# A change to a kernel

A Trainium2 kernel in raw Bass. Each change is traced through the code before it is run; then its result is given, and at the end why.

## The inputs

The reference program's inputs, by name, type and shape:

~~~text
x: float32 [4, 512, 512]
ctx_512: float32 [4, 512, 128]
L0_xattn_W0: float32 [8, 128, 64]
L0_xattn_a_self0: float32 [8, 64]
L0_xattn_a_neigh0: float32 [8, 64]
L0_xattn_b0: float32 [8, 64]
L0_xattn_W1: float32 [8, 512, 64]
L0_xattn_a_self1: float32 [8, 64]
L0_xattn_a_neigh1: float32 [8, 64]
L0_xattn_b1: float32 [8, 64]
L0_ffn_gate_w: float32 [64, 512]
L0_ffn_gate_up_proj: float32 [64, 512, 384]
L0_ffn_down_proj: float32 [64, 192, 512]
L0_ffn_shared_gate_w: float32 [384, 512]
L0_ffn_shared_up_w: float32 [384, 512]
L0_ffn_shared_down_w: float32 [512, 384]
~~~

## The kernel

This version passes the check below. Parts that the changes do not touch are left out, as marked.

~~~python
from contextlib import ExitStack
import concourse.bass as bass
import concourse.mybir as mybir
F32 = mybir.dt.float32
U32 = mybir.dt.uint32
I32 = mybir.dt.int32
F16 = mybir.dt.float16
ALU = mybir.AluOpType
ACT = mybir.ActivationFunctionType
AX_X = mybir.AxisListType.X
P = 128
B, N, D = 4, 512, 512
FIN, H, O = 128, 8, 64
T = B * N
NT = T // P
TB = N // P
KC = D // P
E, TOPK, CAP = 64, 6, 128
I = 192
IH = I // 2
SI = 2 * I
SC = SI // P
ROW = D + E
# ... lines 24 to 33 stand in the diff
EG = E // 8
ROUND = 12582912.0
FORCE_GENERAL = False
def due(value):
# ... lines 38 to 44 left out
def allocate(nc, ctx, k):
    def sb(name, shape, dt=F32):
        return ctx.enter_context(nc.sbuf_tensor(name, shape, dt))
    k.x = sb("x", [P, NT, D])
    k.ident = sb("ident", [P, P])
    k.ones = sb("ones", [P, P])
    k.flag = sb("flag", [1, 1], I32)
    k.gateT = sb("gateT", [P, KC, E])
    k.upT = sb("upT", [P, KC, 2 * SI])
    k.downT = sb("downT", [P, SC, D])
    k.mhalf = sb("mhalf", [P, NT])
# ... lines 56 to 61 left out
    k.pick_a = sb("pick_a", [P, (2 * SLO - 1) * SHI], F16)
    k.pick_z = sb("pick_z", [P, (2 * SLO - 1) * SHI], F16)
# ... lines 64 to 67 left out
def main_block(nc, k, a):
    with ExitStack() as ctx:
        def sb(name, shape, dt=F32):
            return ctx.enter_context(nc.sbuf_tensor(name, shape, dt))
        def sem(name):
            return ctx.enter_context(nc.semaphore(name))
# ... lines 74 to 86 left out
        sumsq = sb("sumsq", [P, NT])
        gap = sb("gap", [P, NT])
        rowstat = sb("rowstat", [P, 2])
        small = sb("small", [H, 5, O])
        bounds = sb("bounds", [H, 8])
# ... lines 92 to 98 left out
        table = sb("table", [P, E], U32)
        token_of = sb("token_of", [P, E])
        spare = sb("spare", [P, E])
        spare2 = sb("spare2", [P, E])
# ... lines 103 to 106 left out
        with ExitStack() as first:
# ... lines 108 to 123 left out
            cross = at("cross", [P, EG, SLO, 8], F16)
# ... lines 125 to 156 left out
        y = sb("y", [P, YB, D])
        shid = [shid0, shid1]
        nodes_in = [sem(f"nodes_in{b}") for b in range(B)]
        x_in = [sem(f"x_in{b}") for b in range(B)]
        w0_in, b0_in, small_in, w1_in, b1_in, raw_in = (sem(s) for s in ("w0_in", "b0_in", "small_in", "w1_in", "b1_in", "raw_in"))
        consts, vch, pch = sem("consts"), sem("vch"), sem("pch")
        node_ready, top_ready, ix_ready = (sem(s) for s in ("node_ready", "top_ready", "ix_ready"))
        node2_in = [sem(f"node2_in{j}") for j in range(2)]
        node_stored = [sem(f"node_stored{b}") for b in range(B)]
        feat_out = [sem(f"feat_out{t}") for t in range(TB)]
        picked_in = [sem(f"picked_in{t}") for t in range(TB)]
        turn_done, turn_sb = sem("turn_done"), sem("turn_sb")
        l1_done, l1_exp, h1_ready = (sem(s) for s in ("l1_done", "l1_exp", "h1_ready"))
        l2_done, s2_ready, l2_exp, z2_ready, x2_ready = (sem(s) for s in ("l2_done", "s2_ready", "l2_exp", "z2_ready", "x2_ready"))
        absw_done, colsum_done, colsum_read = (sem(s) for s in ("absw_done", "colsum_done", "colsum_read"))
        abs_small, abs_nodes, squared, sq_ready, sq_rstd = (
            sem(s) for s in ("abs_small", "abs_nodes", "squared", "sq_ready", "sq_rstd"))
        stats_ready, stats_done = sem("stats_ready"), sem("stats_done")
        var_ready, rstd_ready, xn_ready = (sem(s) for s in ("var_ready", "rstd_ready", "xn_ready"))
        rows_out = [sem(f"rows_out{j}") for j in range(2)]
        wts_out = [sem(f"wts_out{j}") for j in range(2)]
        logits, below_ready, exp_done, rsum_ready, wts_full = (
            sem(s) for s in ("logits", "below_ready", "exp_done", "rsum_ready", "wts_full"))
        sel_ready, seen_ready, pos_done, lo_ready, onehot_ready, tbl_done = (
            sem(s) for s in ("sel_ready", "seen_ready", "pos_done", "lo_ready", "onehot_ready", "tbl_done"))
        resthot_ready, resttbl_done, cross2_ready, spare_done = (
            sem(s) for s in ("resthot_ready", "resttbl_done", "cross2_ready", "spare_done"))
        cross_ready, fin_done, table_ready = (sem(s) for s in ("cross_ready", "fin_done", "table_ready"))
        sup_done, sg_ready, shid_ready, sdn_done, x3_ready = (
            sem(s) for s in ("sup_done", "sg_ready", "shid_ready", "sdn_done", "x3_ready"))
        w_in = [sem(f"ew_in{u}") for u in range(U)]
        g_in = [sem(f"eg_in{u}") for u in range(GX)]
# ... lines 189 to 202 stand in the diff
        GT, GU, HT, DN = bank[5:7], (bank[0], bank[7]), bank[3], bank[4]
        wt = []
        for c in range(KC):
            wt.append(([gate_raw[:, :].rearrange("e (p c) -> e c p", c=KC)[:, c, :]], E, k.gateT[:, c, :]))
        for c in range(KC):
            for g in range(2):
                wt.append(([raw[:, g * SC + s, :].rearrange("q (p c) -> q c p", c=KC)[:, c, :] for s in range(SC)],
                           P, k.upT[:, c, g * SI:(g + 1) * SI]))
        for s in range(SC):
# ... lines 212 to 218 stand in the diff
                order.append(("nodes", n // TB + 2))
            order += [("wt", j) for j in wt_of(n)]
# ... lines 221 to 234 stand in the diff
        def earlier(e):
            return sum(lane(d) == lane(e) for d in range(e))
        in_lane = [sum(lane(e) == j for e in range(E)) for j in range(2)]
# ... lines 238 to 245 stand in the diff
        with nc.Block() as block:
            @block.sync
            def _(sp):
# ... lines 249 to 262 left out
                def clear(n):
                    if n == 0:
                        sp.wait_ge(zeroed, 1)
                    sp.dma_start(sums[n % 2][n // 2 * 2 * P:(n // 2 + 1) * 2 * P, :].rearrange("(p t) d -> p t d", t=2),
                                 shid0[:, 0:2, :]).then_inc(sums_clear, 16)
# ... lines 268 to 273 left out
                def load_expert(e):
                    u = e % U
# ... lines 276 to 281 left out
                sp.dma_start(w0[:].rearrange("f (h o) -> f h o", h=H),
# ... lines 283 to 309 left out
                for e in range(U):
                    load_expert(e)
                for e in range(U, E):
                    sp.wait_ge(dn_done, e - U + 1)
                    load_expert(e)
# ... lines 315 to 320 stand in the diff
                sp.wait_ge(y_ready, E)
                for b in range(B):
                    load_sum(0, b)
                for b in range(B):
                    store_out(b)
                sp.wait_ge(out_stored, 16 * B)
            @block.gpsimd
            def _(pool):
# ... lines 329 to 333 left out
                count(nc.gpsimd.memset(k.ident[:], 0.0))
                nc.gpsimd.affine_select(out=k.ident[:], in_=k.ident[:], compare_op=ALU.not_equal, fill=1.0,
                                        base=0, pattern=[[-1, P]], channel_multiplier=1)
                nc.gpsimd.memset(k.ones[:], 1.0)
                nc.gpsimd.memset(k.mhalf[:], -0.5).then_inc(consts, 1)
                nc.gpsimd.memset(shid0[:], 0.0).then_inc(zeroed, 1)
                nc.gpsimd.iota(digit_i[:], pattern=[[1, SHI]], base=0, channel_multiplier=0)
                nc.gpsimd.iota(token_i[:], pattern=[[N, B], [1, TB]], base=1, channel_multiplier=TB)
                nc.gpsimd.memset(k.tri[:], 1.0 / SLO)
                nc.gpsimd.memset(k.eighth[:], 1.0 / SLO)
                nc.gpsimd.memset(k.strict[:], 1.0 / SLO)
                nc.gpsimd.memset(k.upto[:], 1.0 / SLO)
                nc.gpsimd.memset(k.pick_a[:], 0.0)
                count(nc.gpsimd.memset(k.pick_z[:], 0.0))
                mid = slice((SLO - 1) * SHI, SLO * SHI)
# ... lines 349 to 368 left out
                pool.sem_inc(consts, 1)
# ... lines 370 to 375 left out
                def pick(b):
                    pool.wait_ge(node2_in[b % 2], 16 * TB * (b // 2 + 1))
                    for t in range(TB):
                        pool.wait_ge(feat_out[t], 16 * (b + 1))
                    if b:
                        pool.wait_ge(x2_ready, b * TB)
                    for t in range(TB):
                        pool.indirect_dma_start(
                            picked[:, t, :], None, a[f"feat_dram{b}"],
                            bass.IndirectOffsetOnAxis(ap=node2[:, b * TB + t:b * TB + t + 1], axis=0)).then_inc(picked_in[t], 16)
                def scale(b):
                    here = slice(b * TB, (b + 1) * TB)
                    pool.wait_ge(var_ready, b + 1)
                    if b >= 2:
                        pool.wait_ge(xn_ready, (b - 1) * TB)
                    count(nc.gpsimd.tensor_tensor(k.rstd[:, here], k.rstd[:, here], k.mhalf[:, here], ALU.pow))
                    nc.gpsimd.tensor_tensor(shift[:, b % 2, :], negmean[:], k.rstd[:, here], ALU.mult).then_inc(rstd_ready, 1)
# ... lines 393 to 402 left out
                def weigh(b):
                    pool.wait_ge(sel_ready, b + 1)
                    pool.wait_ge(exp_done, b + 1)
                    count(nc.gpsimd.tensor_tensor(ex[:], ex[:], sel[:, b * TB:(b + 1) * TB, :], ALU.mult))
# ... lines 407 to 409 left out
                    nc.gpsimd.tensor_tensor(wts[:, b % 2], ex[:],
                                            rsum[:].rearrange("p (t u) -> p t u", u=1).broadcast_to([P, TB, E]),
                                            ALU.mult).then_inc(wts_full, 1)
                    pool.wait_ge(wts_full, b + 1)
                    pool.dma_start(a["rows_dram"][b * N:(b + 1) * N, D:ROW].rearrange("(p t) r -> p t r", t=TB),
                                   wts[:, b % 2]).then_inc(wts_out[b % 2], 16)
                node_of_node(0)
# ... lines 417 to 438 stand in the diff
                    if earlier(e):
                        pool.wait_ge(added[lane(e)], 16 * earlier(e))
                    pool.indirect_dma_start(sums[lane(e)], bass.IndirectOffsetOnAxis(ap=table[:, e:e + 1], axis=0),
                                            y[:, e % YB, :], None, compute_op=ALU.add).then_inc(added[lane(e)], 16)
                def gather(e):
                    if e >= GX:
                        pool.wait_ge(y_ready, e - GX + 1)
                    pool.indirect_dma_start(gx[:, e % GX, :], None, a["rows_dram"][:, :],
                                            bass.IndirectOffsetOnAxis(ap=table[:, e:e + 1], axis=0)).then_inc(g_in[e % GX], 16)
                for j in range(2):
                    pool.wait_ge(rows_out[j], 32)
                    pool.wait_ge(wts_out[j], 32)
# ... lines 451 to 461 stand in the diff
            def _(pe):
                def begin_turn(what):
                    if turn[what] >= 2:
                        pe.wait_ge(turn_sb, turn[what] - 1)
                    return XT[turn[what] % 2]
                def nodes_turn(b):
                    pe.wait_ge(nodes_in[b], 16)
                    to = begin_turn(("nodes", b))
                    for t in range(TB):
                        last = nc.tensor.transpose(to[:, t * P:(t + 1) * P], nodes[:, b * TB + t, :], k.ident[:])
                    last.then_inc(turn_done, 1)
                def weight_turn(j):
# ... lines 474 to 477 left out
                    for q, src in enumerate(parts):
                        last = nc.tensor.transpose(to[:, q * r:(q + 1) * r], src, k.ident[0:r, 0:r])
                    last.then_inc(turn_done, 1)
                def xn_turn(n):
                    pe.wait_ge(xn_ready, n + 1)
                    to = begin_turn(("xn", n))
                    for c in range(KC):
                        last = nc.tensor.transpose(to[:, c * P:(c + 1) * P], rows[:, (n // TB) % 2, n % TB, c * P:(c + 1) * P],
                                                   k.ident[:])
                    last.then_inc(turn_done, 1)
# ... lines 488 to 507 left out
                def gate(b):
                    pe.wait_ge(turn_sb, turn[("xn", b * TB + TB - 1)] + 1)
# ... lines 510 to 514 left out
                def turn_logits(b):
                    pe.wait_ge(turn_sb, turn[("lg", b)] + 1)
                    if b >= 2:
                        pe.wait_ge(lo_ready, b - 1)
                    elif b:
                        pe.wait_ge(s2_ready, NT)
                    else:
                        pe.wait_ge(colsum_read, 1)
                    for t in range(TB):
                        last = nc.tensor.transpose(RANKS[b][:, t * E:(t + 1) * E], lgT[:, t * P:(t + 1) * P], k.ident[0:E, 0:E])
                    last.then_inc(logits, 1)
                def place(b):
                    pe.wait_ge(sel_ready, b + 1)
                    if b:
                        pe.wait_ge(seen_ready, b)
                    else:
                        nc.tensor.matmul(POS[:, RPOS], k.tri[:], rest[:], start=True, stop=True)
                    mine = sel[:, b * TB:(b + 1) * TB, :]
                    last = nc.tensor.matmul(RANKS[b], k.tri[:], mine.rearrange("p t e -> p (t e)"), start=True, stop=False)
                    if b:
                        last = nc.tensor.matmul(RANKS[b], k.eighth[:],
                                                seen[:, b:b + 1, :].broadcast_to([P, TB, E]), start=False, stop=False)
                    for t in range(TB - 1):
                        nc.tensor.matmul(RANKS[b][:, (t + 1) * E:TB * E], k.upto[:],
                                         mine[:, t:t + 1, :].broadcast_to([P, TB - 1 - t, E]), start=False, stop=False)
                    for t in range(1, TB):
                        last = nc.tensor.matmul(RANKS[b][:, 0:t * E], k.strict[:],
                                                mine[:, t:t + 1, :].broadcast_to([P, t, E]), start=False, stop=(t == TB - 1))
                    last.then_inc(pos_done, 1)
                def invert(b):
                    pe.wait_ge(onehot_ready, b + 1)
                    if b == 0:
                        pe.wait_ge(colsum_read, 2)
                    for t in range(TB):
                        for g in range(EG):
                            last = nc.tensor.matmul(TBL[:, g * 64:(g + 1) * 64], ones_hi[:, t, g].rearrange("p a e -> p (a e)"),
                                                    ones_lo[:, t, :, g * 8:(g + 1) * 8],
                                                    start=(b == 0 and t == 0 and g == 0), stop=(b == B - 1 and t == TB - 1),
                                                    skip_group_check=True)
                    last.then_inc(tbl_done, 1)
# ... lines 555 to 566 left out
                def half_up(b, s, g):
                    m = b * SC + s
                    if s == 0 and b:
                        pe.wait_ge(x3_ready, b * TB)
# ... lines 571 to 578 left out
                def shared_down(b, t):
                    n = b * TB + t
                    if t >= 2:
                        pe.wait_ge(x3_ready, n - 1)
                    else:
                        pe.wait_ge(shid_ready, b * SC + SC)
                    for s in range(SC):
                        last = nc.tensor.matmul(UP[t % 2][:], shid[b % 2][:, s, t * P:(t + 1) * P], k.downT[:, s, :],
                                                start=(s == 0), stop=(s == SC - 1))
                    last.then_inc(sdn_done, 1)
                def unit(u):
                    b, r = u // units, u % units
                    if r < 2 * SC:
                        half_up(b, r // 2, r % 2)
                    else:
                        shared_down(b, r - 2 * SC)
# ... lines 595 to 600 left out
                for n in range(NT):
                    b, t = n // TB, n % TB
                    if b + 1 < B:
                        first_layer(b + 1, t)
                    if t == TB - 1 and b + 2 < B:
# ... lines 606 to 615 left out
                        last.then_inc(colsum_done, 1)
                    for m in xn_of.get(n, ()):
                        xn_turn(m)
                    if n == 13:
# ... lines 620 to 661 stand in the diff
                        pe.wait_ge(gxT_ready, e - 1)
                    for c in range(KC):
                        last = nc.tensor.transpose(GT[e % 2][:, c * P:(c + 1) * P], gx[:, e % GX, c * P:(c + 1) * P], k.ident[:])
                    last.then_inc(gT_done, 1)
                def down(e):
                    pe.wait_ge(hidT_ready, e + 1)
                    if e:
                        pe.wait_ge(y_ready, e)
                    for j in range(2):
                        last = nc.tensor.matmul(DN[:], hidT[:, e % 2, j, :], dn_w[:, e % U, j, :],
                                                start=(j == 0), stop=(j == 1))
                    last.then_inc(dn_done, 1)
                pe.wait_ge(table_ready, 1)
                transposes(0)
                for e in range(E):
                    pe.wait_ge(w_in[e % U], 64 * (e // U + 1))
# ... lines 678 to 680 left out
                    for c in range(KC):
                        last = nc.tensor.matmul(GU[e % 2][:, 0:2 * I], gxT[:, e % 2, c, :], gu_w[:, e % U, c, :],
                                                start=(c == 0), stop=(c == KC - 1))
                    last.then_inc(gu_done, 1)
# ... lines 685 to 691 stand in the diff
                    pe.wait_ge(hid_ready, e + 1)
                    for j in range(2):
# ... lines 694 to 699 stand in the diff
                    act.wait_ge(turn_done, turn[what] + 1)
                    nc.scalar.activation(dst, src_of(XT[turn[what] % 2]), ACT.Copy).then_inc(turn_sb, 1)
                def copy_nodes(b):
# ... lines 703 to 708 left out
                def copy_xn(n):
                    if n == 0:
                        act.wait_ge(colsum_done, 1)
                    evict(("xn", n), xnT[:, :, n * P:(n + 1) * P], lambda src: src[:].rearrange("p (c q) -> p c q", c=KC))
                def copy_logits(b):
# ... lines 714 to 717 left out
                    evict(("lg", b), lgT[:], lambda src: src[0:E, :])
# ... lines 719 to 737 left out
                def squares(n):
# ... lines 739 to 741 left out
                    nc.scalar.activation(square[:, n % 2, :], k.x[:, n, :], ACT.Square, accum_out=sumsq[:, n:n + 1]).then_inc(squared, 1)
                def norm(n):
                    b, t = n // TB, n % TB
                    if t == 0:
                        act.wait_ge(rstd_ready, b + 1)
                        if b >= 2:
                            act.wait_ge(rows_out[b % 2], 16)
                    nc.scalar.activation(rows[:, b % 2, t, :].rearrange("q (c p) -> q p c", c=KC),
                                         k.x[:, n, :].rearrange("q (p c) -> q p c", c=KC), ACT.Identity,
                                         scale=k.rstd[:, n:n + 1], bias=shift[:, b % 2, t:t + 1]).then_inc(xn_ready, 1)
# ... lines 752 to 769 left out
                act.dma_start(b1bc[:], a["b1"].rearrange("h o -> (h o)").rearrange("(u d) -> u d", u=1)
                              .broadcast_to([P, H * O])).then_inc(b1_in, 16)
# ... lines 772 to 776 left out
                for n in range(NT + 1):
                    b, t = n // TB, n % TB
                    if b + 1 < B:
# ... lines 780 to 782 left out
                    for m in xn_of.get(n - 1, ()):
                        copy_xn(m)
                    if n - 1 == 13:
                        copy_logits(0)
                    if t == TB - 1 and b + 2 < B:
# ... lines 788 to 797 left out
                    if n == 9:
                        norm(0)
                    if n == 10:
                        norm(1)
                        norm(2)
                    if n == 11:
                        norm(3)
                    if n == 12:
# ... lines 806 to 814 stand in the diff
                for t in range(TB):
                    norm(2 * TB + t)
                for t in range(TB):
                    copy_xn(2 * TB + t)
# ... lines 819 to 822 left out
                for t in range(TB):
                    norm(3 * TB + t)
                for t in range(TB):
                    copy_xn(3 * TB + t)
# ... lines 827 to 832 left out
                for j in range(4):
                    nc.scalar.activation(small[:, j, :], small[:, j, :], ACT.Abs,
                                         accum_out=bounds[:, 3 + j:4 + j]).then_inc(abs_small, 1)
# ... lines 836 to 838 left out
                def unit(u):
                    b, r = u // units, u % units
                    if r < 2 * SC and r % 2 == 0:
                        silu(b, r // 2)
# ... lines 843 to 849 left out
                for e in range(E):
                    act.wait_ge(gu_done, e + 1)
                    if e:
                        act.wait_ge(hid_ready, e)
                    nc.scalar.activation(eg[:], GU[e % 2][:, 0:I], ACT.Silu).then_inc(eg_ready, 1)
# ... lines 855 to 861 stand in the diff
                def link(ins):
                    chain[0] += 1
                    ins.then_inc(vch, 1)
                    dve.wait_ge(vch, chain[0])
# ... lines 866 to 913 left out
                def sum_of_exp(b):
                    dve.wait_ge(exp_done, b + 1)
                    if b:
                        dve.wait_ge(wts_full, b)
                    nc.vector.reciprocal(rsum[:], esum[:]).then_inc(rsum_ready, 1)
                def choose(b):
                    lg = RANKS[b].rearrange("p (t e) -> p t e", t=TB)
# ... lines 921 to 935 left out
                    if b == 0:
                        link(nc.vector.tensor_scalar(mine, krep[:, :, 0:E], -500.0, None, ALU.is_lt))
                        nc.vector.tensor_scalar(rest[:], sel[:, 0, :], -1.0, 1.0, ALU.mult, ALU.add).then_inc(sel_ready, 1)
                        dve.wait_ge(sel_ready, 1)
                        nc.vector.tensor_scalar(resttok[:], rest[:], k.token[:, 0:1], None, ALU.mult)
                    else:
                        nc.vector.tensor_scalar(mine, krep[:, :, 0:E], -500.0, None, ALU.is_lt).then_inc(sel_ready, 1)
# ... lines 943 to 948 left out
                def split_high(b):
# ... lines 950 to 952 left out
                    if b == 0:
                        link(nc.vector.tensor_scalar(rhi[:], POS[:, RPOS], ROUND, -ROUND, ALU.add, ALU.add))
                        nc.vector.scalar_tensor_tensor(rlo[:], rhi[:], -1.0, POS[:, RPOS], ALU.mult, ALU.add)
                    link(nc.vector.tensor_scalar(hi[:].rearrange("p t e -> p (t e)"), RANKS[b], ROUND, -ROUND, ALU.add, ALU.add))
                    nc.vector.scalar_tensor_tensor(lo[:].rearrange("p t e -> p (t e)"), hi[:].rearrange("p t e -> p (t e)"), -1.0,
                                                   RANKS[b], ALU.mult, ALU.add).then_inc(lo_ready, 1)
                    if b:
                        dve.wait_ge(tbl_done, b)
                    for i in range(SHI):
                        nc.vector.tensor_scalar(ones_hi[:, :, :, i, :], hi[:].rearrange("p t (g e) -> p t g e", e=8),
                                                float(i), None, ALU.is_equal)
                def split_low(b):
                    dve.wait_ge(lo_ready, b + 1)
                    for j in range(SLO):
                        last = nc.vector.scalar_tensor_tensor(ones_lo[:, :, j, :], lo[:], j / SLO + 1.0 / (2 * SLO) - 0.5, seltok[:, b % 2],
                                                              ALU.is_equal, ALU.mult)
                    last.then_inc(onehot_ready, 1)
                def split_rest():
                    for j in range(SLO):
                        nc.vector.scalar_tensor_tensor(rest_lo[:, j, :], rlo[:], j / SLO + 1.0 / (2 * SLO) - 0.5, resttok[:],
                                                       ALU.is_equal, ALU.mult)
                    nc.vector.tensor_tensor(rest_hi[:], rhi[:].rearrange("p (g u e) -> p g u e", u=1, e=8).broadcast_to([P, EG, SHI, 8]),
                                            k.digit[:].rearrange("p (v a u) -> p v a u", v=1, u=1).broadcast_to([P, EG, SHI, 8]),
                                            ALU.is_equal).then_inc(resthot_ready, 1)
                def cross_of(dst, src, ready):
                    nc.vector.tensor_tensor(dst[:].rearrange("p g l e -> p (g l) e"), src[:].rearrange("p (x e) -> p x e", e=8),
                                            k.same_e[:].rearrange("p (u e) -> p u e", u=1).broadcast_to([P, 64, 8]),
                                            ALU.mult).then_inc(ready, 1)
                def shared_up(b, s):
                    m = b * SC + s
                    dve.wait_ge(sup_done, 2 * m + 2)
                    dve.wait_ge(sg_ready, m + 1)
                    if s == 0 and b >= 2:
                        dve.wait_ge(sdn_done, (b - 1) * TB)
                    if m == 0:
                        dve.wait_ge(sums_clear, 16 * NT)
# ... lines 989 to 994 stand in the diff
                for t in range(ahead[0]):
                    largest(t)
                for n in range(NT):
# ... lines 998 to 1000 left out
                    if b + 1 < B:
# ... lines 1002 to 1004 left out
                    if n == 2 * TB - 2:
                        dve.wait_ge(consts, 2)
                        nc.vector.memset(key[:], 1.0)
                        nc.vector.tensor_reduce(k.same_e[:], k.ident[:].rearrange("p (a e) -> p e a", e=8), AX_X, ALU.add)
                    if n == 10:
                        dve.wait_ge(colsum_done, 1)
                        for j in range(2):
                            nc.vector.tensor_reduce(f[:, j:j + 1], CS[j][0:1, :], AX_X, ALU.max).then_inc(colsum_read, 1)
                    if n == 14:
                        dve.wait_ge(abs_nodes, 1)
                        nc.vector.tensor_reduce(rowstat[:, 0:1], nodes[:].rearrange("p t f -> p (t f)"),
                                                AX_X, ALU.max).then_inc(abs_nodes, 1)
# ... lines 1017 to 1022 left out
                elu2(NT - 2)
                add(2, (0, 1))
                elu2(NT - 1)
                add(2, (2, 3))
# ... lines 1027 to 1048 stand in the diff
                nc.vector.tensor_tensor(bounds[:, 0:1], bounds[:, 3:4], bounds[:, 4:5], ALU.add)
# ... lines 1050 to 1087 stand in the diff
                        dve.wait_ge(added[lane(e - YB)], 16 * (earlier(e - YB) + 1))
                    nc.vector.tensor_scalar(y[:, e % YB, :], DN[:], gx[:, e % GX, D + e:D + e + 1], None,
                                            ALU.mult).then_inc(y_ready, 1)
                def unit(u):
                    b, r = u // units, u % units
                    if r >= 2 * SC:
                        shared_down(b * TB + r - 2 * SC)
                    elif r % 2:
                        shared_up(b, r // 2)
                for e in range(E):
# ... lines 1098 to 1100 left out
                    nc.vector.tensor_tensor(hid[:].rearrange("s j p -> s p j"), GU[e % 2][:, I:2 * I].rearrange("s (p j) -> s p j", j=2),
                                            eg[:].rearrange("s (p j) -> s p j", j=2), ALU.mult).then_inc(hid_ready, 1)
                    if e:
                        scaled(e - 1)
# ... lines 1105 to 1123 stand in the diff
            return ctx.enter_context(nc.sbuf_tensor(name, shape, dt))
        loaded = ctx.enter_context(nc.semaphore("g_loaded"))
        nodes_in = ctx.enter_context(nc.semaphore("g_nodes_in"))
        g_passed = ctx.enter_context(nc.semaphore("g_passed"))
        xg = sb("g_x", [P, TB, D])
# ... lines 1129 to 1132 left out
        mhalf = sb("g_mhalf", [P, TB])
        mask = sb("g_mask", [P, TB, N])
        inT = sb("g_inT", [P, KC, N])
        feat = sb("g_feat", [P, TB, H * O])
        work = sb("g_work", [P, TB, N])
        attn = sb("g_attn", [P, 2, TB, H])
# ... lines 1139 to 1143 left out
        o = sb("g_o", [P, TB, H * O])
        w0 = sb("g_w0", [P, 1, H * O])
        w1 = sb("g_w1", [P, KC, H * O])
        avec = sb("g_avec", [P, 6, H * O])
        bank = k.psum
# ... lines 1149 to 1162 left out
        def load_weights(sp):
            sp.dma_start(w0[:, 0, :].rearrange("f (h o) -> f h o", h=H), a["W0"].rearrange("h f o -> f h o")).then_inc(loaded, 16)
# ... lines 1165 to 1167 left out
            for j, name in enumerate(("a_self0", "a_neigh0", "b0", "a_self1", "a_neigh1", "b1")):
                sp.dma_start(avec[:, j, :], a[name].rearrange("h o -> (h o)").rearrange("(u d) -> u d", u=1)
                             .broadcast_to([P, H * O])).then_inc(loaded, 16)
            sp.wait_ge(loaded, 16 * (1 + KC + 6))
        for engine in (nc.vector, nc.scalar, nc.tensor, nc.gpsimd, nc.sync):
            engine.sem_inc(g_passed, 1)
# ... lines 1174 to 1219 left out
        with nc.Fori(0, B) as b:
            def load(sp):
# ... lines 1222 to 1224 left out
                sp.sem_inc(g_passed, 1)
# ... lines 1226 to 1249 left out
def general_experts(nc, k, a):
    with ExitStack() as ctx:
# ... lines 1252 to 1257 left out
        xn = sb("ge_xn", [P, KC, P])
# ... lines 1259 to 1279 left out
        bank = k.psum
# ... lines 1281 to 1298 left out
        for engine in (nc.vector, nc.scalar, nc.tensor, nc.gpsimd, nc.sync):
            engine.sem_inc(g_passed, 1)
# ... lines 1301 to 1339 left out
        with nc.Fori(0, E) as e:
            def load(sp):
# ... lines 1342 to 1344 left out
                sp.sem_inc(g_passed, 1)
# ... lines 1346 to 1359 left out
        def store(sp):
# ... lines 1361 to 1363 left out
            sp.wait_ge(stored, 16 * B)
        stage(sync=store)
def build(nc, a):
    k = Kernel()
    with ExitStack() as ctx:
        allocate(nc, ctx, k)
        main_block(nc, k, a)
        flag = nc.values_load(k.flag[0:1, 0:1], min_val=0, max_val=1)
# ... lines 1372 to 1400 left out
~~~

## The check

Each version is built for the chip and then run in the instruction-level simulator with its race detector on. The run must end, and the outputs must be finite and agree with the reference within bounds. A version can fail by a data race, a semaphore race, a deadlock, NaN or inf, wrong values, a read of memory that it has not written, or a refusal by the build. The simulator fills memory that was never written with NaN and refuses most reads of bytes that still belong to an earlier tile.

## Change 1, to the kernel above

~~~diff
--- before.py
+++ after.py
@@ -24,10 +24,12 @@
 EPS = 1e-5
 LRELU = 0.2
 MASK_VAL = -1e10
-U = 5
+U = 6
 GX = 6
 YB = 8
-LAST = 4
+LAST = 2
+EARLY = 5
+LATE = 8
 EXP_FLOOR = -87.336
 SLO = 8
 SHI = CAP // SLO
@@ -189,14 +191,14 @@
         gT_done, gxT_ready, gu_done, eg_ready, hid_ready, hT_done, hidT_ready, dn_done, y_ready = (
             sem(s) for s in ("egT_done", "gxT_ready", "gu_done", "eg_ready", "hid_ready",
                              "hT_done", "hidT_ready", "dn_done", "y_ready"))
-        zeroed, sums_clear = sem("zeroed"), sem("sums_clear")
+        zeroed, sums_clear, all_sent = sem("zeroed"), sem("sums_clear"), sem("all_sent")
         added = [sem(f"added{j}") for j in range(2)]
         sum_in = [[sem(f"sum{j}_in{b}") for b in range(B)] for j in range(2)]
         merged, total_ready, out_stored = (sem(s) for s in ("merged", "total_ready", "out_stored"))
         bank = k.psum
         L1, L2, XT = bank[1:3], bank[3:5], bank[5:7]
         LGS, RPOS, RFIN, LIST = (slice(0, 256), slice(256, 512)), slice(256, 320), slice(320, 384), slice(384, 448)
-        POS, TBL, RTB, ST = bank[0], bank[7], bank[3], bank[4]
+        POS, TBL, RTB, ST = bank[0], bank[7], bank[3], bank[3]
         RANKS = [(bank[0], bank[4])[b % 2][:, LGS[b % 2]] for b in range(B)]
         CS = (bank[0], bank[7])
         UP = bank[1:3]
@@ -212,7 +214,7 @@
             wt.append(([raw_down[:, c, s * P:(s + 1) * P] for c in range(KC)], P, k.downT[:, s, :]))
         def wt_of(n):
             return range(2 * (n - 2), min(2 * (n - 2) + 2, len(wt))) if 2 <= n < 2 + (len(wt) + 1) // 2 else ()
-        xn_of = {10: (0,), 11: (1, 2), 12: (3,), 14: (4, 5), 15: (6, 7)}
+        xn_of = {10: (0,), 11: (1, 2), 12: (3,), 15: (4, 5)}
         order = [("nodes", 0), ("nodes", 1)]
         for n in range(NT):
             if n % TB == TB - 1 and n // TB + 2 < B:
@@ -221,14 +223,13 @@
             order += [("xn", m) for m in xn_of.get(n, ())]
             if n == 13:
                 order.append(("lg", 0))
-        order.append(("lg", 1))
+        order += [("xn", 6), ("xn", 7), ("lg", 1)]
         order += [("xn", m) for m in range(2 * TB, 3 * TB)] + [("lg", 2)]
         order += [("xn", m) for m in range(3 * TB, 4 * TB)] + [("lg", 3)]
         turn = {what: at_ for at_, what in enumerate(order)}
         units = 10
-        spread = E - LAST
         def first_unit(e):
-            return min(e * units * (B - 1) // spread, units * (B - 1))
+            return EARLY + min(e * (units * B - EARLY - LATE) // (E - 2), units * B - EARLY - LATE)
         sums = [a["out"], nc.dram_tensor("odd_sum", (T, D), F32, kind="Internal").ap()]
         def lane(e):
             return e % 2 if e < E - LAST else 0
@@ -238,8 +239,7 @@
         gu_flat = gu_w[:].rearrange("p u c n -> p (u c n)")
         def part_of(j, b):
             if j == 0:
-                return (gu_flat[:, b * TB * D:(b + 1) * TB * D].rearrange("p (t d) -> p t d", t=TB) if b < B - 1
-                        else y[:, TB:2 * TB, :])
+                return gu_flat[:, b * TB * D:(b + 1) * TB * D].rearrange("p (t d) -> p t d", t=TB)
             return xnT[:, :, b * N:(b + 1) * N] if b < B - 1 else y[:, 0:TB, :]
         node_after = {7: 2, 11: 3}
         ahead = [2, 3, 5, 7, 8, 9, 10, 11, 12, 12, 13, 14, 15, 15, 16] + [NT] * 3
@@ -315,6 +315,7 @@
                 sp.wait_ge(added[1], 16 * in_lane[1])
                 sp.wait_ge(added[0], 16 * (earlier(E - LAST)))
                 sp.wait_ge(x3_ready, NT - TB)
+                sp.wait_ge(y_ready, E - YB + TB)
                 for b in range(B):
                     load_sum(1, b)
                 sp.wait_ge(added[0], 16 * in_lane[0])
@@ -417,22 +418,20 @@
                 node_of_node(1)
                 pick(0)
                 scale(0)
+                pick(1)
                 node_of_node(2)
-                pick(1)
                 scale(1)
                 pick(2)
                 node_of_node(3)
                 count_seen(0)
+                scale(2)
                 pick(3)
-                scale(2)
                 weigh(0)
                 count_seen(1)
                 scale(3)
                 weigh(1)
                 count_seen(2)
                 weigh(2)
-                pool.wait_ge(sq_ready, 1)
-                nc.gpsimd.tensor_tensor(sumsq[:], sumsq[:], k.mhalf[:], ALU.pow).then_inc(sq_rstd, 1)
                 weigh(3)
                 def scatter(e):
                     pool.wait_ge(y_ready, e + 1)
@@ -451,11 +450,14 @@
                 pool.wait_ge(table_ready, 1)
                 for e in range(GX):
                     gather(e)
+                pool.wait_ge(sq_ready, 1)
+                nc.gpsimd.tensor_tensor(sumsq[:], sumsq[:], k.mhalf[:], ALU.pow).then_inc(sq_rstd, 1)
                 pool.wait_ge(sums_clear, 16 * NT)
                 for e in range(E):
                     scatter(e)
                     if e + GX < E:
                         gather(e + GX)
+                pool.sem_inc(all_sent, 1)
                 for j in range(2):
                     pool.wait_ge(added[j], 16 * in_lane[j])
             @block.tensor
@@ -620,42 +622,45 @@
                         gate(0)
                     if n == 14:
                         turn_logits(0)
+                xn_turn(6)
+                xn_turn(7)
+                place(0)
                 gate(1)
-                place(0)
                 turn_logits(1)
                 unit(0)
                 for t in range(TB):
                     xn_turn(2 * TB + t)
                 place(1)
-                invert(0)
                 gate(2)
                 turn_logits(2)
+                invert(0)
                 unit(1)
                 for t in range(TB):
                     xn_turn(3 * TB + t)
                 gate(3)
+                turn_logits(3)
                 place(2)
                 invert(1)
                 invert_rest()
-                turn_logits(3)
                 unit(2)
                 place(3)
-                invert(2)
-                unit(3)
                 pe.wait_ge(cross2_ready, 1)
                 collect(RFIN, cross2, k.pick_z, lambda lo_: lo_).then_inc(spare_done, 1)
+                unit(3)
+                invert(2)
                 invert(3)
                 pe.wait_ge(cross_ready, 1)
                 collect(LIST, cross, k.pick_a, lambda lo_: SLO - 1 - lo_).then_inc(fin_done, 1)
-                pe.wait_ge(stats_ready, 1)
-                for j in range(2):
-                    nc.tensor.matmul(ST[0:1, j * P:(j + 1) * P], rowstat[:, j:j + 1], k.ident[:], start=True, stop=True)
-                for j in range(3):
-                    last = nc.tensor.matmul(ST[0:1, 2 * P + j * H:2 * P + (j + 1) * H], bounds[:, j:j + 1], k.ident[0:H, 0:H],
-                                            start=True, stop=True)
-                last.then_inc(stats_done, 1)
-                for u in range(4, units):
+                for u in range(4, EARLY):
                     unit(u)
+                def statistics():
+                    pe.wait_ge(stats_ready, 1)
+                    for j in range(2):
+                        nc.tensor.matmul(ST[0:1, j * P:(j + 1) * P], rowstat[:, j:j + 1], k.ident[:], start=True, stop=True)
+                    for j in range(3):
+                        last = nc.tensor.matmul(ST[0:1, 2 * P + j * H:2 * P + (j + 1) * H], bounds[:, j:j + 1], k.ident[0:H, 0:H],
+                                                start=True, stop=True)
+                    last.then_inc(stats_done, 1)
                 def transposes(e):
                     pe.wait_ge(g_in[e % GX], 16 * (e // GX + 1))
                     if e >= 2:
@@ -685,7 +690,7 @@
                     if e + 1 < E:
                         transposes(e + 1)
                     for u in range(first_unit(e), first_unit(e + 1)):
-                        unit(units + u)
+                        unit(u)
                     if e:
                         down(e - 1)
                         pe.wait_ge(hidT_ready, e)
@@ -694,6 +699,9 @@
                         last = nc.tensor.transpose(HT[0:IH, j * P:(j + 1) * P], hid[:, j, :], k.ident[:])
                     last.then_inc(hT_done, 1)
                 down(E - 1)
+                statistics()
+                for u in range(units * B - LATE, units * B):
+                    unit(u)
             @block.scalar
             def _(act):
                 def evict(what, dst, src_of):
@@ -806,9 +814,11 @@
                         nc.scalar.activation(nodes[:], nodes[:], ACT.Abs).then_inc(abs_nodes, 1)
                     if n == 13:
                         store_rows(0)
-                    if n in (13, 14):
-                        norm(2 * n - 22)
-                        norm(2 * n - 21)
+                    if n in (14, 15):
+                        norm(2 * n - 24)
+                        norm(2 * n - 23)
+                copy_xn(6)
+                copy_xn(7)
                 copy_logits(1)
                 store_rows(1)
                 gate_exp(0)
@@ -855,7 +865,9 @@
                     if e + 1 < E:
                         gx_copy(e + 1)
                     for u in range(first_unit(e), first_unit(e + 1)):
-                        unit(units + u)
+                        unit(u)
+                for u in range(units * B - LATE, units * B):
+                    unit(u)
             @block.vector
             def _(dve):
                 chain = [0]
@@ -989,6 +1001,8 @@
                     nc.vector.tensor_tensor(shid[b % 2][:, s, :], UP[1][:], sg[:, m % 2, :], ALU.mult).then_inc(shid_ready, 1)
                 def shared_down(t):
                     dve.wait_ge(sdn_done, t + 1)
+                    if t >= NT - TB:
+                        dve.wait_ge(merged, t + 1)
                     nc.vector.tensor_tensor(k.x[:, t, :], UP[t % 2][:], k.x[:, t, :], ALU.add).then_inc(x3_ready, 1)
                 for c in range(KC):
                     first_layer(0, c)
@@ -1027,22 +1041,31 @@
                 scale_of(2)
                 split_high(0)
                 choose(1)
+                split_low(0)
                 add(3, range(TB))
                 scale_of(3)
-                split_low(0)
-                split_rest()
                 choose(2)
                 split_high(1)
                 split_low(1)
+                split_rest()
                 shared_up(0, 0)
                 choose(3)
                 split_high(2)
                 split_low(2)
+                sum_of_exp(3)
                 dve.wait_ge(resttbl_done, 1)
                 cross_of(cross2, RTB, cross2_ready)
                 split_high(3)
                 split_low(3)
-                sum_of_exp(3)
+                dve.wait_ge(spare_done, 1)
+                nc.vector.tensor_copy(spare[:], POS[:, RFIN])
+                shared_up(0, 1)
+                dve.wait_ge(tbl_done, B)
+                cross_of(cross, TBL, cross_ready)
+                dve.wait_ge(fin_done, 1)
+                link(nc.vector.scalar_tensor_tensor(spare2[:], POS[:, LIST], 0.0, spare[:], ALU.is_equal, ALU.mult))
+                link(nc.vector.scalar_tensor_tensor(token_of[:], spare2[:], -1.0, POS[:, LIST], ALU.add, ALU.add))
+                nc.vector.tensor_copy(table[:], token_of[:]).then_inc(table_ready, 1)
                 dve.wait_ge(squared, NT)
                 nc.vector.tensor_scalar(sumsq[:], sumsq[:], 1.0 / D, EPS, ALU.mult, ALU.add).then_inc(sq_ready, 1)
                 dve.wait_ge(abs_small, 5)
@@ -1050,38 +1073,28 @@
                 nc.vector.tensor_tensor(bounds[:, 1:2], bounds[:, 5:6], bounds[:, 6:7], ALU.add)
                 nc.vector.tensor_reduce(bounds[:, 2:3], small[:, 4, :], AX_X, ALU.max)
                 link(nc.vector.tensor_tensor(gap[:], top[:, :, 0], top[:, :, 1], ALU.subtract))
-                dve.wait_ge(spare_done, 1)
-                nc.vector.tensor_copy(spare[:], POS[:, RFIN])
-                dve.wait_ge(tbl_done, B)
-                cross_of(cross, TBL, cross_ready)
-                shared_up(0, 1)
-                dve.wait_ge(sq_rstd, 1)
-                link(nc.vector.tensor_tensor(gap[:], gap[:], sumsq[:], ALU.mult))
-                link(nc.vector.tensor_scalar(gap[:], gap[:], -0.99, 23.7 * 6e-7, ALU.mult, ALU.add))
-                nc.vector.tensor_reduce(rowstat[:, 1:2], gap[:], AX_X, ALU.max).then_inc(stats_ready, 1)
-                dve.wait_ge(fin_done, 1)
-                link(nc.vector.scalar_tensor_tensor(spare2[:], POS[:, LIST], 0.0, spare[:], ALU.is_equal, ALU.mult))
-                link(nc.vector.scalar_tensor_tensor(token_of[:], spare2[:], -1.0, POS[:, LIST], ALU.add, ALU.add))
-                nc.vector.tensor_copy(table[:], token_of[:]).then_inc(table_ready, 1)
-                shared_up(0, 2)
-                dve.wait_ge(stats_done, 1)
-                for j in range(2):
-                    nc.vector.tensor_reduce(f[:, 2 + j:3 + j], ST[0:1, j * P:(j + 1) * P], AX_X, ALU.max)
-                link(nc.vector.tensor_reduce(f[:, 4:7], ST[0:1, 2 * P:2 * P + 3 * H].rearrange("p (j h) -> p j h", h=H), AX_X, ALU.max))
-                link(nc.vector.tensor_scalar(f[:, 0:2], f[:, 0:2], 1.002 * SLO, 1e-4, ALU.mult, ALU.add))
-                for t in range(TB):
-                    shared_down(t)
-                link(nc.vector.tensor_tensor(f[:, 8:9], f[:, 2:3], f[:, 0:1], ALU.mult))
-                link(nc.vector.tensor_tensor(f[:, 9:10], f[:, 8:9], f[:, 6:7], ALU.add))
-                link(nc.vector.tensor_tensor(f[:, 9:10], f[:, 9:10], f[:, 1:2], ALU.mult))
-                link(nc.vector.tensor_tensor(f[:, 8:9], f[:, 8:9], f[:, 4:5], ALU.mult))
-                link(nc.vector.scalar_tensor_tensor(f[:, 9:10], f[:, 9:10], f[:, 5:6], f[:, 8:9], ALU.mult, ALU.add))
-                link(nc.vector.tensor_scalar(f[:, 9:10], f[:, 9:10], -2.1 / MASK_VAL, -120.0 / MASK_VAL, ALU.mult, ALU.add))
-                link(nc.vector.tensor_tensor(f[:, 10:11], f[:, 9:10], f[:, 3:4], ALU.add))
-                link(nc.vector.tensor_scalar(f[:, 11:12], f[:, 10:11], 0.0, -1.0, ALU.is_lt, ALU.mult))
-                link(nc.vector.tensor_scalar(k.flag[:], f[:, 11:12], 1.0, None, ALU.add))
-                if FORCE_GENERAL:
-                    link(nc.vector.memset(k.flag[:], 1))
+                def statistics():
+                    dve.wait_ge(sq_rstd, 1)
+                    link(nc.vector.tensor_tensor(gap[:], gap[:], sumsq[:], ALU.mult))
+                    link(nc.vector.tensor_scalar(gap[:], gap[:], -0.99, 23.7 * 6e-7, ALU.mult, ALU.add))
+                    nc.vector.tensor_reduce(rowstat[:, 1:2], gap[:], AX_X, ALU.max).then_inc(stats_ready, 1)
+                def judge():
+                    dve.wait_ge(stats_done, 1)
+                    for j in range(2):
+                        nc.vector.tensor_reduce(f[:, 2 + j:3 + j], ST[0:1, j * P:(j + 1) * P], AX_X, ALU.max)
+                    link(nc.vector.tensor_reduce(f[:, 4:7], ST[0:1, 2 * P:2 * P + 3 * H].rearrange("p (j h) -> p j h", h=H), AX_X, ALU.max))
+                    link(nc.vector.tensor_scalar(f[:, 0:2], f[:, 0:2], 1.002 * SLO, 1e-4, ALU.mult, ALU.add))
+                    link(nc.vector.tensor_tensor(f[:, 8:9], f[:, 2:3], f[:, 0:1], ALU.mult))
+                    link(nc.vector.tensor_tensor(f[:, 9:10], f[:, 8:9], f[:, 6:7], ALU.add))
+                    link(nc.vector.tensor_tensor(f[:, 9:10], f[:, 9:10], f[:, 1:2], ALU.mult))
+                    link(nc.vector.tensor_tensor(f[:, 8:9], f[:, 8:9], f[:, 4:5], ALU.mult))
+                    link(nc.vector.scalar_tensor_tensor(f[:, 9:10], f[:, 9:10], f[:, 5:6], f[:, 8:9], ALU.mult, ALU.add))
+                    link(nc.vector.tensor_scalar(f[:, 9:10], f[:, 9:10], -2.1 / MASK_VAL, -120.0 / MASK_VAL, ALU.mult, ALU.add))
+                    link(nc.vector.tensor_tensor(f[:, 10:11], f[:, 9:10], f[:, 3:4], ALU.add))
+                    link(nc.vector.tensor_scalar(f[:, 11:12], f[:, 10:11], 0.0, -1.0, ALU.is_lt, ALU.mult))
+                    link(nc.vector.tensor_scalar(k.flag[:], f[:, 11:12], 1.0, None, ALU.add))
+                    if FORCE_GENERAL:
+                        link(nc.vector.memset(k.flag[:], 1))
                 def scaled(e):
                     dve.wait_ge(dn_done, e + 1)
                     if e >= YB:
@@ -1105,19 +1118,36 @@
                     dve.wait_ge(hT_done, e + 1)
                     nc.vector.tensor_copy(hidT[:, e % 2, :, :].rearrange("p j q -> p (j q)"), HT[0:IH, 0:2 * P]).then_inc(hidT_ready, 1)
                     for u in range(first_unit(e), first_unit(e + 1)):
-                        unit(units + u)
+                        unit(u)
+                    if e == 1:
+                        statistics()
                 scaled(E - 1)
+                judge()
                 def merge(j, b):
                     dve.wait_ge(sum_in[j][b], 16)
                     for n in range(b * TB, (b + 1) * TB):
-                        if j == 0:
+                        if j == 0 and b < B - 1:
                             dve.wait_ge(merged, n + 1)
+                        elif j == 0 or b < B - 1:
+                            dve.wait_ge(x3_ready, n + 1)
                         nc.vector.tensor_tensor(k.x[:, n, :], k.x[:, n, :], part_of(j, b)[:, n - b * TB, :],
                                                 ALU.add).then_inc((total_ready, merged)[j], 1)
-                dve.wait_ge(x3_ready, NT)
-                for j in (1, 0):
-                    for b in range(B):
-                        merge(j, b)
+                last = B - 1
+                dve.wait_ge(all_sent, 1)
+                merge(1, 0)
+                shared_up(last, 1)
+                merge(1, 1)
+                merge(1, 2)
+                merge(0, 0)
+                shared_up(last, 2)
+                merge(1, last)
+                merge(0, 1)
+                shared_down(last * TB)
+                shared_down(last * TB + 1)
+                merge(0, 2)
+                shared_down(last * TB + 2)
+                shared_down(last * TB + 3)
+                merge(0, last)
 def general_block(nc, k, a):
     with ExitStack() as ctx:
         def sb(name, shape, dt=F32):
~~~

### Trace

1. The hunks in order.
- Constants: `U` 5→6, `LAST` 4→2, new `EARLY = 5`, `LATE = 8`.
- Names: new semaphore `all_sent`; `ST` moves from bank 4 to bank 3; `xn_of`, `order`, `first_unit` and `part_of(0, 3)` change.
- SP adds a wait on `y_ready`.
- Pool: `pick(1)`, `scale(2)` and the `sumsq` power move; `sem_inc(all_sent, 1)` is added.
- PE: turns, `place`, `invert`, `collect` and statistics are reordered, with a tail of 8 units.
- ACT: norms, copies and unit ranges move.
- DVE: the placement order changes, `statistics`/`judge` move into and after the expert loop, and merges interleave with the last batch.

2. Transpose turns. `wt` has 4+8+3 = 15 entries, so its turns end at n=9. The new order is lg0, xn4, xn5, xn6, xn7, lg1. PE issues xn4 and xn5 at n=15, then xn6 and xn7. ACT handles `xn_of.get(n - 1)` at n=16 (xn4, xn5), then `copy_xn(6)`, `copy_xn(7)`, `copy_logits(1)`. The orders agree. With lg0 at index k, xn5 waits for `turn_sb` k+1, which ACT's copy of lg0 at n=14 gives. xn6 waits for the copy of xn4. Norms 4,5 run at n=14 and 6,7 at n=15, before those turns need them.

3. Could Pool's order close a cycle? `scale(1)` needs `var_ready` 2, so `add(1)`, so `pick(1)`, which precedes it. `node_of_node(2)` raises `node2_in[0]` only after `pick(0)` has waited on it. `scale(2)` needs DVE's `scale_of(2)`, which stands before `add(3)`, the consumer of `pick(3)`. `pick(3)` needs `x2_ready` 12, from `add(2)`. None waits on a later item. The body of `node_of_node` is left out.

4. Placement. DVE runs `split_high(0)`, `choose(1)`, `split_low(0)`, `choose(2)`, `split_high(1)`, `split_low(1)`, `split_rest`. PE runs `place(0)`, gate/logits 1, `place(1)`, gate/logits 2, `invert(0)`. `choose(1)` gets logits before `invert(0)` asks for `onehot_ready` 1. `split_high(1)` gets `tbl_done` 1. `turn_logits(3)` waits for `lo_ready` 2, raised before `choose(3)` asks for its logits. `seltok` slot 1 is rewritten by `choose(3)` after `split_low(1)`. `rhi` and `rlo` are written only for b=0, so the later `split_rest` still finds them.

5. PSUM collisions here? RANKS 0 and 2 are in bank 0, 1 and 3 in bank 4. `turn_logits(2)` writes bank 0 after `lo_ready` 1, when DVE's reads of RANKS[0] and RPOS are past. `turn_logits(3)` writes bank 4 after `lo_ready` 2. `place(2)` writes bank 0 after `sel_ready` 3, while `choose(3)` reads bank 4. The RFIN collect follows `cross2_ready`, after `split_high(2)`'s reads; the LIST collect follows `cross_ready`, issued after the copy of RFIN. Its start clears written-bits, not RFIN data, as the Trainium skill's PSUM page says.

6. `split_high(3)` waits for `tbl_done` 3, now behind PE's RFIN collect and `unit(3)`. The collect needs `cross2_ready`, which DVE raises before `split_high(3)`. `unit(3)` is half_up(0,1,1), whose UP[1] was consumed by `shared_up(0, 0)`. `sum_of_exp(3)` needs `exp_done` 4 and `wts_full` 3. `choose(3)` precedes it, but ACT's gate_exp positions and the earlier `sum_of_exp` calls are left out. In the passing order it also preceded `cross_ready`, so any dependency on `unit(4)` was already excluded. The newly critical PE position is after `place(3)`, with units 0 to 2 issued.

7. Units. The early ones are 0..4. `first_unit(0)=5`, `first_unit(3)=5+81//62=6`, `first_unit(62)=32`, `first_unit(64)=32`; the tail is 32..39. DVE's `shared_up(0, 0)` and `(0, 1)` are early and unit 5 gives `(0, 2)` at e=2. Unit 31 gives `shared_up(3, 0)`; the tail names `(3, 1)`, `(3, 2)` and four `shared_down`. At most one unit falls in an expert, so PE's waits meet DVE's previous expert. At `shared_down(3, 2)`, PE waits for `x3_ready` 13, which `shared_down(12)` supplies.

8. Statistics. DVE raises `stats_ready` at e=1, after Pool's `sq_rstd`. Pool waits for `sq_ready` after six gathers; DVE raises it after `table_ready` and before the loop. PE writes ST in bank 3 after `down(63)`, which waited for `hidT_ready` 64, so HT's last read is over. `judge` reads ST after `stats_done`; `scaled(63)` reads DN in bank 4. `rowstat`, `bounds`, `gap`, `sumsq` and `small` are declared outside `first`. The squares of `k.x` end before `shared_down` because `squared, NT` is awaited first.

9. `LAST = 2`: odd experts 1..61 are 31 in lane 1; even experts 0..60 are 31 in lane 0, and 62, 63 join lane 0. SP waits for 496 on both lanes, so scatters through 61 are done. Slots `y[:, 0:4]` last held experts 56..59, so the load may overwrite them; `y_ready` 60 also orders their writers. Experts 60..63 use slots 4..7. xnT batches 0..2 are dead at `x3_ready` 12; batch 3 remains for half_up.

10. `part_of(0, 3)` ends at element 4·2048 = 8192. `gu_flat` has 6·4·384 = 9216, so it is in bounds. Its load waits for `y_ready` 64, after all expert matmuls.

11. Merges. `merge(1, 0..2)` waits for `x3_ready` n+1, at most 12, already reached. `merge(1, 3)` runs on raw `k.x` and raises `merged` to 16. `shared_down(12..15)` waits for `merged` 13..16, and `merge(0, 3)` waits for `x3_ready` 13..16. `merge(0, 0..2)` waits on `merged`. Every read-modify-write of `k.x` is fenced, and `total_ready` rises in batch order.

12. Could DVE's `all_sent` wait hang? Pool reaches it after `scatter(63)`, needing `y_ready` 64 from `scaled(63)`, which precedes the wait. PE's half_up(3,2,1) needs `shared_up(3, 1)`, after `merge(1, 0)`; SP's load for that needs nothing from PE's tail.

13. Space. `U` adds 4·384·4 + 2·512·4 = 10240 bytes per partition. The allocation list is partly left out, so no total can be formed. The overlay under `first` and the waits before the initial `load_expert` calls are also left out.

14. The printed waits close the moved pairs traced above, apart from those that rest on left-out lines. The riskiest access is the load into `y[:, 0:4]` during the last scatters, closed by `sp.wait_ge(added[0], 16 * (earlier(E - LAST)))` with the wait on `added[1]`. The residual risk is space or an overlay shifted by the sixth slot. The forecast is a pass.

Verdict before the run: it passes the check (chance of passing: 77 in 100).

### Result

The version passed the check. It also gave the right result on a Trainium2 chip.

## Why change 1 passed

A near version failed with a data race:

~~~text
PsumBankConflict: PSUM bank conflict (core 0): DVE READ(bank1) and the earlier PE WRITE(bank1) both use PSUM bank 1, partitions 0-31, and nothing orders them: the earlier instruction is PE instruction #511 and engine DVE is only synchronized with PE instructions through #500.
Prior Instruction I-1980 :  PE Matmult out=[dt.float32@bank1_set:[[512, 128], [1, 512]]] in=[dt.float32@downT_set+1024:[[1536, 128], [1, 512]], dt.float32@shid0_set+1024:[[1536, 128], [1, 128]]] start_tensor_calc=False stop_tensor_calc=True tile_size=(128, 128) tile_position=(0, 0)  update:S[sdn_done]++1
[cut]
~~~

From that version to this one:

~~~diff
--- before.py
+++ after.py
@@ -199,5 +199,5 @@
         L1, L2, XT = bank[1:3], bank[3:5], bank[5:7]
         LGS, RPOS, RFIN, LIST = (slice(0, 256), slice(256, 512)), slice(256, 320), slice(320, 384), slice(384, 448)
-        POS, TBL, RTB, ST = bank[0], bank[7], bank[3], bank[1]
+        POS, TBL, RTB, ST = bank[0], bank[7], bank[3], bank[3]
         RANKS = [(bank[0], bank[4])[b % 2][:, LGS[b % 2]] for b in range(B)]
         CS = (bank[0], bank[7])
@@ -692,6 +692,4 @@
                     for u in range(first_unit(e), first_unit(e + 1)):
                         unit(u)
-                    if e == 2:
-                        statistics()
                     if e:
                         down(e - 1)
@@ -702,4 +700,5 @@
                     last.then_inc(hT_done, 1)
                 down(E - 1)
+                statistics()
                 for u in range(units * B - LATE, units * B):
                     unit(u)
@@ -1123,7 +1122,6 @@
                     if e == 1:
                         statistics()
-                    if e == 3:
-                        judge()
                 scaled(E - 1)
+                judge()
                 def merge(j, b):
                     dve.wait_ge(sum_in[j][b], 16)
~~~

The fragile place is the flag statistics in PSUM: `judge()` on DVE reads `ST` while PE goes on writing. The near version had `ST` in `bank[1]`, which is `UP[0]`, with PE `statistics()` at `e == 2` and DVE `judge()` at `e == 3`. The message's prior instruction updates `sdn_done`, with both operands at `+1024`: s = 2, t = 0, a `shared_down` into `UP[0]`. Likely it is unit 6, `shared_down(0, 0)`, issued at e = 4. For t = 0 PE waits for `shid_ready`, and no printed wait there follows `judge()`. DVE was ordered only through #500, while the write is #511.

Here `ST` is `bank[3]`, shared in the loop with `HT`. PE calls `statistics()` after `down(E - 1)`, whose `pe.wait_ge(hidT_ready, e + 1)` reaches 64, so DVE's last `HT` read is over. `judge()` waits for `stats_done`. Afterwards PE issues only units 32 to 39; `shared_down` writes `UP`, banks 1 and 2 (`half_up`'s body is partly left out). `scaled` reads bank 4.

The deciding rule is that two engines in one bank and quadrant need an order. It comes from the message and the Trainium skill's PSUM page. The move to bank 3 without the later calls was not run.

The trace in hindsight. The forecast was right. Steps 7 and 8 carry the deciding part: unit 5 at e = 2, units 32 to 39 last, and bank 3 entered after `hidT_ready` 64. Step 8 closed only the entry to bank 3; it did not state that PE's remaining writes go elsewhere while `judge()` reads, which is the side the near version broke. Recounted: 15 weight turns, 27 spread units, 496 per lane, 8192 of 9216 elements, `x3_ready` 13, 10240 bytes. Step 6 leaned on unseen `gate_exp` positions, step 12 on `half_up`'s unseen waits, step 13 on the unseen allocation list and dtype. The pass settles that this build fits, that the run ends, and that no overlay fault shows in the checked run.

To carry over. When a PSUM scratch result is moved in time or to another bank, check both sides: that other engines' earlier reads and writes of that bank and quadrant have finished before the write, and that no other engine's later read or write there can begin before the result's reader is done.
